# A change to a kernel

A Trainium2 kernel in raw Bass. Each change is traced through the code before it is run; then its result is given, and at the end why.

## The inputs

From the reference program:

~~~python
kernel_name = 'mk_xattn_ffn_d1_seqx_r2_1e09b0'
~~~

The reference program's inputs, by name, type and shape:

~~~text
x: float32 [32, 512, 512]
ctx_1024: float32 [32, 512, 512]
L0_xattn_igate_w: float32 [8, 1536]
L0_xattn_igate_b: float32 [8]
L0_xattn_fgate_w: float32 [8, 1536]
L0_xattn_fgate_b: float32 [8]
L0_xattn_out_w: float32 [512]
L0_ffn_attn_mask: bool [2048, 2048]
L0_ffn_Wg: float32 [512, 16]
L0_ffn_Wq: float32 [16, 512, 64]
L0_ffn_bq: float32 [16, 64]
L0_ffn_Wkv: float32 [16, 512, 128]
L0_ffn_bkv: float32 [16, 128]
L0_ffn_Wo: float32 [16, 64, 512]
L0_ffn_bo: float32 [512]
L0_ffn_ln_g: float32 [512]
L0_ffn_ln_b: float32 [512]
~~~

## The kernel

This version passes the check below. Parts that the changes do not touch are left out, as marked.

~~~python
from contextlib import ExitStack
import concourse.bass as bass
from concourse import mybir
ALU = mybir.AluOpType
ACT = mybir.ActivationFunctionType
AX = mybir.AxisListType
F32 = mybir.dt.float32
BF16 = mybir.dt.bfloat16
P = 128
MASKED = -1.0e30
LOWEST = -3.0e38
LN_EPS = 1e-5
DEN_EPS = 1e-6
class Rings:
    def __init__(self, steps, chunks):
        self.steps, self.chunks = steps, chunks
        self.transposed, self.small = {}, {}
        for g in steps:
            for kind, G in (("ctx", g + 8), ("hat", g + 8), ("x1", g - 3)):
                if 0 <= G < chunks:
                    self.transposed[kind, G] = len(self.transposed) + 1
            for slot in range(3):
                key = self.gate_key(g, slot)
                if key is not None:
                    self.small[key] = len(self.small) + 1
    def gate_key(self, g, slot):
        kind = (("gates", "columns", "logits"), ("cumsum", "g_rows", None), ("m_columns", None, None),
                ("rows", "router", None))[g % 4][slot]
        n = {"router": g // 4 - 1, "logits": g // 4 - 2}.get(kind, g // 4 + 1)
        return (kind, n) if kind and 0 <= n < self.chunks // 4 else None
def inner(G):
    return G - G // 4
def outer(G):
    return G + 1 - (G + 1) // 4
def log_at(G, kind):
    base = 3 * G - (G + 3) // 4
    if G % 4:
        return base + 1 + ("inter", 0, 1).index(kind)
    return base + 1 + kind
def after(eng, sem, value):
    if value > 0:
        eng.wait_ge(sem, value)
def recurrence_stage(nc, scope, nb, args, x1_dram, keep):
    x, ctx, consts, gate_w, gate_b, out_w, wg = args
    logits_all, rstd_all, moments = keep
    S, E = x.shape[1:]
    NC, KC, NH = S // P, E // P, 8
    DH = E // NH
    V = DH + 1
    NE = logits_all.shape[2]
    NG = 2 * NH
    GC = NG + NH
    CHUNKS = nb * NC
    AHEAD, BEHIND = 13, 5
    XR, CR, TR, HR, VR, NR = 20, 14, 9, 3, 3, 4
    steps = range(-AHEAD, CHUNKS + BEHIND)
    order = Rings(steps, CHUNKS)
    def sb(name, shape, dt=F32):
        return scope.enter_context(nc.sbuf_tensor("rec_" + name, shape, dt))
    def psum(name):
        return scope.enter_context(nc.psum_tensor("rec_" + name, [P, 4 * P], F32))
    def sem(name):
        return scope.enter_context(nc.semaphore("rec_" + name))
    xr = sb("x_ring", [P, XR, E])
    cin = sb("ctx_ring", [P, CR, E])
    xh = sb("x_hat", [P, HR, E])
    qt = sb("q_t", [P, TR, KC, P])
# ... lines 68 to 72 left out
    em = [sb(f"em{i}", [P, KC, P]) for i in range(2)]
# ... lines 74 to 85 left out
    sel_g = sb("sel_g", [P, 2, KC, P], BF16)
    sel_m = sb("sel_m", [P, 2, KC, P], BF16)
    sel_q = sb("sel_q", [P, 2, KC, P], BF16)
# ... lines 89 to 103 left out
    lnf = sb("ln_f", [P, NC, NH])
    negf = sb("neg_f", [P, NC, NH])
    logf = sb("log_f", [P, NC, NH])
    cums = sb("cums", [P, NC, NH])
    gm = sb("gm", [P, 2, NC, NH])
    rest1 = sb("rest1", [P, 2, NC, NH])
    mrow = sb("m_rows", [NH, S])
    floor = sb("floor", [NH, S])
    exarg = sb("ex_arg", [P, 2, NC, NH])
    ex = [sb(f"ex{p}", [P, 2, NC, NH]) for p in range(2)]
    rin = sb("rows_in", [P, NC, 2, 4, NH], BF16)
    rows = [sb(f"rows{p}", [P, S], BF16) for p in range(2)]
    xstat = sb("x_stat", [P, 2, 6])
    xagg = sb("x_agg", [P, 4, 2])
    xve = sb("x_ve", [P, 2])
    xrn = sb("x_rn", [P, 4, 2])
    ystat = sb("y_stat", [P, 2, 6])
    yve = sb("y_ve", [P, NC])
    dab = sb("den_abs", [P, 2, NH])
    den = sb("den", [P, 2, NH])
    dsq = sb("den_sq", [P, 2, NH])
    ssum = sb("ssum", [P, 2, NH])
    harg = sb("harg", [P, 2, NH])
    hrs = sb("hrs", [P, 2, NH])
    l_ps = psum("l_ps")
    s_ps = [psum(f"s_ps{e}") for e in range(2)]
    o_ps = [psum(f"o_ps{e}") for e in range(2)]
    u_ps = psum("u_ps")
    tp_ps = psum("tp_ps")
    sm_ps = psum("sm_ps")
    x_in = [sem(f"x_in{i}") for i in range(8)]
    c_in = [sem(f"c_in{i}") for i in range(8)]
    x1_st = [sem(f"x1_st{i}") for i in range(4)]
    const_in, setup, link_s, mean_set, means = sem("const_in"), sem("setup"), sem("setup_link"), sem("mean_set"), sem("means")
    pool_set = sem("pool_set")
    x_link, x_var, x_ve, x_pow, x_rs = sem("x_link"), sem("x_var"), sem("x_ve_done"), sem("x_pow"), sem("x_rs")
    x_hat = sem("x_hat_done")
    tp_full, tp_read = sem("tp_full"), sem("tp_read")
    sm_full, sm_read = sem("sm_full"), sem("sm_read")
    abs_done, exp_done, ln_done, logf_done = sem("abs_done"), sem("exp_done"), sem("ln_done"), sem("logf_done")
    negf_done, negm_done = sem("negf_done"), sem("negm_done")
    part0, rest0, part1, rin_done = sem("part0"), sem("rest0"), sem("part1"), sem("rin_done")
    ex_done = sem("ex_done")
    v1_done, kw_done, qe_done, dec_done = sem("v1_done"), sem("kw_done"), sem("qe_done"), sem("dec_done")
    l_full, l_read, s_full, c_done = sem("l_full"), sem("l_read"), sem("s_full"), sem("c_done")
    o_full, o_read, u_full, st_done = sem("o_full"), sem("o_read"), sem("u_full"), sem("st_done")
    dab_done, den_done, dsq_done, sq_done = sem("dab_done"), sem("den_done"), sem("dsq_done"), sem("sq_done")
    ssum_done, harg_done = sem("ssum_done"), sem("harg_done")
    hrs_done, hn_done, hw_done, x1_done = sem("hrs_done"), sem("hn_done"), sem("hw_done"), sem("x1_done")
    y_link, y_var, y_ve, y_rs = sem("y_link"), sem("y_var"), sem("y_ve_done"), sem("y_rs")
    NLOADS = 9
    def valid(G):
        return 0 <= G < CHUNKS
    def dram_tile(t, G):
        return t[G // NC, G % NC * P:(G % NC + 1) * P, :]
    def small(eng, sig, key, step=0):
        after(eng, sig, order.small[key] + step)
    block = scope.enter_context(nc.Block())
    @block.sync
    def _(sp):
        for dst, src in ((ident[:], consts[0]), (triu[:], consts[1]), (ones[:], consts[2]), (gw_in[:], gate_w),
                         (gbias[:], gate_b), (w8[:], out_w), (wr[:], wg),
                         (kt[:].rearrange("p t k s -> p (t k s)")[:, 0:16 * P], consts[4:20].rearrange("n p f -> p n f")),
                         (qt[:].rearrange("p t k s -> p (t k s)")[:, 0:5 * P], consts[20:25].rearrange("n p f -> p n f"))):
            sp.dma_start(dst, src).then_inc(const_in, 16)
        def load_x(G):
            after(sp, x_var, G - 7)
            if G >= XR:
                sp.wait_ge(x1_st[G % 4], 16 * ((G - XR) // 4 + 1))
                sp.wait_ge(y_var, G - XR + 1)
                sp.wait_ge(tp_full, order.transposed["x1", G - XR])
            sp.dma_start(xr[:, G % XR, :], dram_tile(x, G)).then_inc(x_in[G % 8], 16)
        def load_ctx(G):
            old = G - CR
            if G >= 8:
                sp.wait_ge(tp_full, order.transposed["ctx", G - 8])
            after(sp, v1_done, old + 1)
            if old >= 0:
                sp.wait_ge(kw_done, outer(old))
            sp.dma_start(cin[:, G % CR, :], dram_tile(ctx, G)).then_inc(c_in[G % 8], 16)
        def store(G):
            sp.wait_ge(x1_done, G + 1)
            after(sp, x1_st[G % 4], 16 * (G // 4))
            sp.dma_start(dram_tile(x1_dram, G), xr[:, G % XR, :]).then_inc(x1_st[G % 4], 16)
        for g in steps:
            if valid(g + 13):
                load_x(g + 13)
            if valid(g + 12):
                load_ctx(g + 12)
            if valid(g - 3):
                store(g - 3)
        for i in range(4):
            sp.wait_ge(x1_st[i], 16 * (CHUNKS // 4))
    @block.gpsimd
    def _(pool):
        nc.gpsimd.memset(mean_w[:], 1.0 / E).then_inc(mean_set, 1)
        nc.gpsimd.memset(v1[:], 1.0)
        for p in range(2):
            nc.gpsimd.memset(rows[p][:], 0.0)
        nc.gpsimd.memset(rin[:], 0.0)
        nc.gpsimd.memset(deps[:], (DH * LN_EPS) ** 0.5 * DEN_EPS)
        nc.gpsimd.memset(leps[:], LN_EPS)
        nc.gpsimd.memset(floor[:], LOWEST)
        nc.gpsimd.memset(mhalf[:], -0.5).then_inc(pool_set, 1)
        pool.wait_ge(pool_set, 1)
        pool.wait_ge(setup, 1)
        def weigh_keys(G):
            n, c = divmod(G, NC)
            pool.wait_ge(ex_done, n + 1)
            if outer(G) > 2:
                pool.wait_ge(u_full, outer(G) - 2)
            pool.wait_ge(c_in[G % 8], 16 * (G // 8 + 1))
            w = ex[n % 2][:, 0, c, :].unsqueeze(2).broadcast_to([P, NH, DH])
            nc.gpsimd.tensor_tensor(kw[:, outer(G) % 2], cin[:, G % CR, :].rearrange("p (h d) -> p h d", h=NH), w,
                                    ALU.mult).then_inc(kw_done, 1)
        def values(G):
            n, c = divmod(G, NC)
            small(pool, sm_read, ("columns", n))
            if G >= VR:
                pool.wait_ge(o_full, G - VR + 1)
                pool.wait_ge(u_full, outer(G - VR))
            pool.wait_ge(c_in[G % 8], 16 * (G // 8 + 1))
            mean = gates[n % 2][:, c, NG:GC].unsqueeze(2).broadcast_to([P, NH, DH])
            nc.gpsimd.tensor_tensor(v1[:, G % VR, :, 0:DH], cin[:, G % CR, :].rearrange("p (h d) -> p h d", h=NH), mean,
                                    ALU.subtract).then_inc(v1_done, 1)
        def input_scales(G):
            i = G % 4
            pool.wait_ge(x_ve, G // 2 + 1)
            after(pool, x_hat, G - 2)
            nc.gpsimd.tensor_tensor(xrn[:, i:i + 2, 0], xve[:], mhalf[:, 0:2], ALU.pow).then_inc(x_pow, 1)
        def head_scales(G):
            pool.wait_ge(dsq_done, G + 1)
            pool.wait_ge(ssum_done, G + 1)
            nc.gpsimd.tensor_tensor(harg[:, G % 2], dsq[:, G % 2], ssum[:, G % 2], ALU.add).then_inc(harg_done, 1)
            pool.wait_ge(harg_done, G + 1)
            after(pool, hn_done, G - 1)
            nc.gpsimd.tensor_tensor(hrs[:, G % 2], harg[:, G % 2], mhalf[:], ALU.pow).then_inc(hrs_done, 1)
        def log_forget(n):
            pool.wait_ge(ln_done, n + 1)
            pool.wait_ge(negf_done, n + 1)
            if n:
                small(pool, sm_full, ("cumsum", n - 1))
            nc.gpsimd.tensor_tensor(logf[:], negf[:], lnf[:], ALU.add).then_inc(logf_done, 1)
        def first_rest(n):
            pool.wait_ge(part0, n + 1)
            nc.gpsimd.tensor_tensor(rest1[:], gm[:], rin[:, :, :, 0, :].rearrange("p c a h -> p a c h"), ALU.subtract
                                    ).then_inc(rest0, 1)
        def second_rest(n):
            pool.wait_ge(part1, n + 1)
            nc.gpsimd.tensor_tensor(rin[:, :, :, 2, :], rest1[:].rearrange("p a c h -> p c a h"), rin[:, :, :, 1, :],
                                    ALU.subtract).then_inc(rin_done, 1)
        def out_weights(G):
            h = hn[G % 2][:].rearrange("p h d -> p (h d)")
            pool.wait_ge(hn_done, G + 1)
            nc.gpsimd.tensor_tensor(h, h, w8[:], ALU.mult).then_inc(hw_done, 1)
        def token_scales(n):
            pool.wait_ge(y_ve, n + 1)
            nc.gpsimd.tensor_tensor(rstd_all[:, :, n], yve[:], mhalf[:, 0:NC], ALU.pow).then_inc(y_rs, 1)
        for g in steps:
# ... lines 263 to 279 left out
            if 0 <= n < nb and g % 4 == 2:
                first_rest(n)
        pool.wait_ge(y_rs, nb)
    @block.tensor
    def _(pe):
# ... lines 285 to 288 left out
        mm.then_inc(means, 1)
        pe.wait_ge(setup, 1)
        pe.wait_ge(pool_set, 1)
        def turn(src, key):
            after(pe, tp_read, order.transposed[key] - 1)
            for k in range(KC):
                mm = nc.tensor.transpose(tp_ps[:, k * P:(k + 1) * P], src[:, k * P:(k + 1) * P], ident[:])
            mm.then_inc(tp_full, 1)
        def turn_ctx(G):
            pe.wait_ge(c_in[G % 8], 16 * (G // 8 + 1))
            turn(cin[:, G % CR, :], ("ctx", G))
        def turn_hat(G):
            pe.wait_ge(x_hat, G + 1)
            turn(xh[:, G % HR, :], ("hat", G))
        def turn_x1(G):
            pe.wait_ge(x1_done, G + 1)
            turn(xr[:, G % XR, :], ("x1", G))
# ... lines 306 to 348 left out
                mm = nc.tensor.transpose(sm_ps[:, 0:P], lsb[:], ident[:])
            mm.then_inc(sm_full, 1)
        def scores(g):
            t = g % TR
            pe.wait_ge(tp_read, order.transposed["hat", g])
            after(pe, c_done, 2 * g)
            for k in range(KC):
                for e in range(2):
                    r = slice(DH * e, DH * (e + 1))
                    mm = nc.tensor.matmul(s_ps[e][:, k * P:(k + 1) * P], kt[r, t, k, :], qt[r, t, k, :],
                                          start=True, stop=True)
            mm.then_inc(s_full, 1)
        def log_inter(G):
            n, c = divmod(G, NC)
            small(pe, sm_read, ("rows", n))
            after(pe, l_read, log_at(G, "inter") - 1)
            src = rows[n % 2]
            for k in range(KC):
                o = l_ps[:, k * P:(k + 1) * P]
                nc.tensor.matmul(o, sel_q[:, 0, k, :], src[:, c * P:(c + 1) * P], start=(k == 0), stop=False)
                mm = nc.tensor.matmul(o, sel_q[:, 1, k, :], src[:, c * P - 1:c * P].broadcast_to([P, P]),
                                      start=False, stop=(k == KC - 1))
            mm.then_inc(l_full, 1)
        def log_decay(G, e):
            n, c = divmod(G, NC)
            small(pe, sm_read, ("rows", n))
            after(pe, l_read, log_at(G, e) - 1)
            cols = rows[n % 2][:, c * P:(c + 1) * P]
            nc.tensor.matmul(l_ps[:], ident_bf[:], mask_bf[:].rearrange("p k s -> p (k s)"), start=True, stop=False)
            nc.tensor.matmul(l_ps[:], cols, sel_g[:, e].rearrange("p k s -> p (k s)"), start=False, stop=False)
            for k in range(KC):
                mm = nc.tensor.matmul(l_ps[:, k * P:(k + 1) * P], sel_m[:, e, k, :], cols, start=False, stop=(k == KC - 1))
            mm.then_inc(l_full, 1)
        def products(g):
            c = g % NC
            pe.wait_ge(v1_done, g + 1)
            after(pe, o_read, 2 * g)
            if c > 0:
                pe.wait_ge(qe_done, inner(g))
                pe.wait_ge(st_done, outer(g - 1))
                for k in range(KC):
                    for s in range(0, P, DH):
                        for e in range(2):
                            r = slice(DH * e, DH * (e + 1))
                            nc.tensor.matmul(o_ps[e][s:s + DH, k * V:(k + 1) * V], qe[g % 2][r, k, s:s + DH],
                                             state[r, k, :], start=(k == 0), stop=False)
            for e in range(2):
                pe.wait_ge(c_done, 2 * g + e + 1)
                for k in range(KC):
                    for s in range(0, P, DH):
                        mm = nc.tensor.matmul(o_ps[e][s:s + DH, k * V:(k + 1) * V], cmat[e][:, k, s:s + DH],
                                              v1[:, g % VR, 2 * k + e, :], start=(c == 0),
                                              stop=(c == 0 or k == KC - 1))
            mm.then_inc(o_full, 1)
        def updates(g):
            pe.wait_ge(kw_done, outer(g))
            after(pe, st_done, outer(g) - 1)
            for k in range(KC):
                for e in range(2):
                    h = 2 * k + e
                    mm = nc.tensor.matmul(u_ps[DH * e:DH * (e + 1), k * V:(k + 1) * V], kw[:, outer(g) % 2, h, :],
                                          v1[:, g % VR, h, :], start=True, stop=True)
            mm.then_inc(u_full, 1)
        for g in steps:
            last, early = g % 4 == 3, g % 2 == 0
            if valid(g) and g % 4:
                scores(g)
            if valid(g + 8):
                turn_ctx(g + 8)
            if valid(g + 1) and not last:
                log_inter(g + 1)
            if order.gate_key(g, 0) and early:
                gate_group(order.gate_key(g, 0))
            if valid(g):
                products(g)
            if order.gate_key(g, 0) and not early:
                gate_group(order.gate_key(g, 0))
            if valid(g + 8) and last:
                turn_hat(g + 8)
            if valid(g + 1) and last:
                scores(g + 1)
            if valid(g + 1):
# ... lines 431 to 446 left out
    def _(act):
        nc.scalar.preload_act_table_set("natural_log_exp_and_others")
        act.wait_ge(setup, 1)
        act.wait_ge(pool_set, 1)
        def put(dst, kind, G, scale=1.0):
            act.wait_ge(tp_full, order.transposed[kind, G])
            nc.scalar.activation(dst.rearrange("p k s -> p (k s)"), tp_ps[:], ACT.Copy, scale=scale).then_inc(tp_read, 1)
        def put_ctx(G):
            after(act, s_full, G - TR + 1)
            put(kt[:, G % TR], "ctx", G)
        def put_hat(G):
            after(act, s_full, G - TR + 1)
            if G - TR > 0:
                act.wait_ge(qe_done, inner(G - TR))
            put(qt[:, G % TR], "hat", G, DH ** -0.5)
        def put_x1(G):
            after(act, sm_full, order.small["router", G // NC - 1] if G >= NC else 0)
            put(yt[:, G % NC], "x1", G)
        def exponential(G, kind, dst):
            act.wait_ge(l_full, log_at(G, kind))
            nc.scalar.activation(dst[:].rearrange("p k s -> p (k s)"), l_ps[:], ACT.Exp).then_inc(l_read, 1)
        def inter_weights(G):
            if G >= 2:
                after(act, qe_done, inner(G - 2))
                after(act, dec_done, 2 * ((G - 2) // 4) + min((G - 2) % 4, 2))
            exponential(G, "inter", em[G % 2])
        def decay(g):
            after(act, st_done, outer(g - 1))
            act.wait_ge(l_read, log_at(g, "inter"))
            for k in range(KC):
                ins = nc.scalar.activation(decayed[:, k, :], state[:, k, :], ACT.Copy, scale=em[g % 2][:, k, P - 1:P])
            ins.then_inc(dec_done, 1)
        def decay_matrix(G, e):
            after(act, c_done, 2 * (G - 1) + e + 1)
            exponential(G, e, dmat[e])
        def numerators(g):
            act.wait_ge(o_full, g + 1)
            if g >= NR:
                act.wait_ge(hn_done, g - NR + 1)
            for e in range(2):
                nc.scalar.activation(num[:, g % NR].rearrange("p (k e) d -> p e k d", e=2)[:, e],
                                     o_ps[e][:, 0:KC * V].rearrange("p (k d) -> p k d", k=KC), ACT.Copy
                                     ).then_inc(o_read, 1)
        def sum_sizes(G):
            act.wait_ge(o_read, 2 * G + 2)
            after(act, den_done, G - 1)
            nc.scalar.activation(dab[:, G % 2], num[:, G % NR, :, DH], ACT.Abs).then_inc(dab_done, 1)
        def squares(G):
            act.wait_ge(o_read, 2 * G + 2)
            after(act, ssum_done, G)
            nc.scalar.activation(sq[:], num[:, G % NR, :, 0:DH], ACT.Square).then_inc(sq_done, 1)
        def denominators(G):
            act.wait_ge(den_done, G + 1)
            after(act, harg_done, G - 1)
            nc.scalar.activation(dsq[:, G % 2], den[:, G % 2], ACT.Square, bias=deps[:, 0:1], scale=(DH * LN_EPS) ** 0.5
                                 ).then_inc(dsq_done, 1)
        def input_variances(G):
            act.wait_ge(x_var, G + 2)
            after(act, x_pow, G // 2)
            nc.scalar.activation(xve[:], xagg[:, G % 4:G % 4 + 2, 1], ACT.Identity, bias=leps[:, 0:1]).then_inc(x_ve, 1)
        def token_variances(n):
            act.wait_ge(y_var, NC * (n + 1))
            after(act, y_rs, n)
            nc.scalar.activation(yve[:], moments[:, n, :, 1], ACT.Identity, bias=leps[:, 0:1]).then_inc(y_ve, 1)
        def parts(n, i):
            if i == 0:
                act.wait_ge(negm_done, n + 1)
                if n:
                    small(act, sm_full, ("rows", n - 1))
                nc.scalar.activation(rin[:, :, :, 0, :], gm[:].rearrange("p a c h -> p c a h"), ACT.Copy).then_inc(part0, 1)
            else:
                act.wait_ge(rest0, n + 1)
                nc.scalar.activation(rin[:, :, :, 1, :], rest1[:].rearrange("p a c h -> p c a h"), ACT.Copy
                                     ).then_inc(part1, 1)
        def normalise(G):
            act.wait_ge(x_rs, G // 2 + 1)
            if G >= HR:
                act.wait_ge(tp_full, order.transposed["hat", G - HR])
            nc.scalar.activation(xh[:, G % HR, :], xr[:, G % XR, :], ACT.Identity, bias=xrn[:, G % 4, 1:2],
                                 scale=xrn[:, G % 4, 0:1]).then_inc(x_hat, 1)
        def log_sigmoid(n):
            small(act, sm_read, ("columns", n))
            after(act, logf_done, n)
            nc.scalar.activation(negf[:], gates[n % 2][:, :, NH:NG], ACT.Relu, scale=-1.0).then_inc(negf_done, 1)
            nc.scalar.activation(absf[:], gates[n % 2][:, :, NH:NG], ACT.Abs).then_inc(abs_done, 1)
            act.wait_ge(abs_done, n + 1)
            nc.scalar.activation(lnf[:], absf[:], ACT.Exp, scale=-1.0).then_inc(exp_done, 1)
            act.wait_ge(exp_done, n + 1)
            nc.scalar.activation(lnf[:], lnf[:], ACT.Ln, bias=1.0).then_inc(ln_done, 1)
        def gate_weights(n):
            small(act, sm_read, ("m_columns", n))
            if n >= 2:
                act.wait_ge(den_done, NC * (n - 1))
                act.wait_ge(kw_done, 3 * (n - 1))
            nc.scalar.activation(ex[n % 2][:], exarg[:], ACT.Exp).then_inc(ex_done, 1)
        for g in steps:
            n = g // 4 + 1
# ... lines 544 to 580 left out
    def _(dve):
        vec = nc.vector
        k = [0]
        def link(ins):
            k[0] += 1
            ins.then_inc(link_s, 1)
            dve.wait_ge(link_s, k[0])
        raw = kt[:].rearrange("p t k s -> p (t k s)")
# ... lines 589 to 595 left out
        vec.tensor_copy(gk[:, :, NG:GC], more[:, 4 * P:4 * P + KC * NH].rearrange("p (k h) -> p k h", k=KC))
        vec.tensor_scalar(gq[:, :, 0:NG], gw_in[:, 0], DH ** 0.5, None, ALU.mult)
        vec.tensor_scalar(w8[:], w8[:], DH ** 0.5, None, ALU.mult)
        vec.tensor_copy(ident_bf[:], ident[:])
        vec.tensor_copy(mask_bf[:], more[:, 0:P].unsqueeze(1).broadcast_to([P, KC, P]))
        vec.tensor_copy(sel_g[:].rearrange(flat2), raw[:, 0:8 * P])
        vec.tensor_copy(sel_m[:].rearrange(flat2), raw[:, 8 * P:16 * P])
        m4 = raw[:, 8 * P:16 * P].rearrange("p (e k s) -> p e k s", e=2, k=KC)
        for e in range(2):
            o = slice(DH * e, DH * (e + 1))
            vec.tensor_copy(sel_q[:, 0, :, o], m4[:, e, :, o])
            vec.tensor_scalar(sel_q[:, 1, :, o], m4[:, e, :, o], -1.0, None, ALU.mult)
        vec.memset(state[:], 0.0)
        dve.wait_ge(means, 1)
        vec.tensor_tensor(wrc[:, :, 0:NE], wr[:], sm_ps[:, 0:NE].unsqueeze(1).broadcast_to([P, KC, NE]), ALU.subtract
                          ).then_inc(setup, 1)
        dve.wait_ge(setup, 1)
        dve.wait_ge(pool_set, 1)
        def weigh(g, e):
            dve.wait_ge(s_full, g + 1)
            dve.wait_ge(l_read, log_at(g, e))
            if g:
                dve.wait_ge(o_full, g)
            vec.tensor_tensor(cmat[e][:].rearrange("p k s -> p (k s)"), s_ps[e][:],
                              dmat[e][:].rearrange("p k s -> p (k s)"), ALU.mult).then_inc(c_done, 1)
        def inter_queries(G):
            dve.wait_ge(l_read, log_at(G, "inter"))
            if G >= 2:
                dve.wait_ge(o_full, G - 1)
            vec.tensor_tensor(qe[G % 2][:], qt[:, G % TR], em[G % 2][:], ALU.mult).then_inc(qe_done, 1)
        def advance(g):
            c = g % NC
            up = u_ps[:, 0:KC * V].rearrange("p (k d) -> p k d", k=KC)
            dve.wait_ge(u_full, outer(g))
            if c == 0:
                vec.tensor_copy(state[:], up).then_inc(st_done, 1)
            else:
                dve.wait_ge(dec_done, 2 * (g // 4) + c)
                vec.tensor_tensor(state[:], decayed[:], up, ALU.add).then_inc(st_done, 1)
        def peaks(G):
            n, c = divmod(G, NC)
            dve.wait_ge(dab_done, G + 1)
            dve.wait_ge(ex_done, n + 1)
            after(dve, dsq_done, G - 1)
            vec.tensor_tensor(den[:, G % 2], dab[:, G % 2], ex[n % 2][:, 1, c, :], ALU.max).then_inc(den_done, 1)
        def variances(G):
            dve.wait_ge(sq_done, G + 1)
            after(dve, harg_done, G - 1)
            vec.tensor_reduce(ssum[:, G % 2], sq[:], AX.X, ALU.add).then_inc(ssum_done, 1)
        def head_norm(G):
            dve.wait_ge(hrs_done, G + 1)
            after(dve, x1_done, G - 1)
            vec.tensor_tensor(hn[G % 2][:], num[:, G % NR, :, 0:DH],
                              hrs[:, G % 2].unsqueeze(2).broadcast_to([P, NH, DH]), ALU.mult).then_inc(hn_done, 1)
        def input_moments(G):
            dve.wait_ge(x_in[G % 8], 16 * (G // 8 + 1))
            if G >= 4:
                dve.wait_ge(x_rs, G // 2 - 1)
            vec.bn_stats(xstat[:, G % 2, :], xr[:, G % XR, :]).then_inc(x_link, 1)
            dve.wait_ge(x_link, G + 1)
            vec.bn_aggr(xagg[:, G % 4, :], xstat[:, G % 2, :]).then_inc(x_var, 1)
        def input_offsets(G):
            i = G % 4
            dve.wait_ge(x_pow, G // 2 + 1)
            vec.tensor_scalar(xrn[:, i, 1:2], xagg[:, i, 0:1], xrn[:, i, 0:1], -1.0, ALU.mult, ALU.mult)
            vec.tensor_scalar(xrn[:, i + 1, 1:2], xagg[:, i + 1, 0:1], xrn[:, i + 1, 0:1], -1.0, ALU.mult, ALU.mult
                              ).then_inc(x_rs, 1)
        def residual(G):
            x1 = xr[:, G % XR, :]
            dve.wait_ge(hw_done, G + 1)
            vec.tensor_tensor(x1, x1, hn[G % 2][:].rearrange("p h d -> p (h d)"), ALU.add).then_inc(x1_done, 1)
        def token_moments(G):
            dve.wait_ge(x1_done, G + 1)
            vec.bn_stats(ystat[:, G % 2, :], xr[:, G % XR, :]).then_inc(y_link, 1)
            dve.wait_ge(y_link, G + 1)
            vec.bn_aggr(moments[:, G // NC, G % NC, :], ystat[:, G % 2, :]).then_inc(y_var, 1)
        flat = "p c h -> p (c h)"
        def gate_step(key):
# ... lines 674 to 676 left out
            if kind == "gates":
                vec.tensor_scalar(gsb[:], sm_ps[:, 0:P], gbias[:, 0:1], None, ALU.add).then_inc(sm_read, 1)
            elif kind == "columns":
                after(dve, v1_done, NC * (n - 1))
                vec.tensor_copy(gates[p][:].rearrange("p c g -> p (c g)"), sm_ps[:, 0:P]).then_inc(sm_read, 1)
            elif kind == "cumsum":
                vec.tensor_copy(cums[:].rearrange(flat), sm_ps[:, 0:NC * NH])
                after(dve, rest0, n)
                vec.tensor_tensor(gm[:, 0], gates[p][:, :, 0:NH], sm_ps[:, 0:NC * NH].rearrange("p (c h) -> p c h", c=NC),
                                  ALU.add).then_inc(sm_read, 1)
            elif kind == "g_rows":
                vec.tensor_tensor_scan(mrow[:], sm_ps[0:NH, :], floor[:], LOWEST, ALU.max, ALU.max
                                       ).then_inc(sm_read, 1)
            elif kind == "m_columns":
                small(dve, sm_read, ("cumsum", n))
# ... lines 692 to 694 left out
                vec.tensor_tensor(exarg[:, 0], gm[:, 0], mcol[:, 1], ALU.subtract)
                vec.tensor_tensor(exarg[:, 1], cums[:], mcol[:, 0], ALU.subtract).then_inc(sm_read, 1)
            elif kind == "rows":
                vec.tensor_copy(rows[p][0:64, :], sm_ps[0:64, 0:256].bitcast(BF16)).then_inc(sm_read, 1)
            elif kind == "router":
                vec.tensor_copy(lsb[:], sm_ps[:, 0:P]).then_inc(sm_read, 1)
            elif kind == "logits":
                vec.tensor_copy(logits_all[:, :, :, n],
                                sm_ps[:, 0:P].rearrange("p (c h) -> p c h", c=NC)[:, :, 0:NE]).then_inc(sm_read, 1)
        for g in steps:
            if valid(g):
# ... lines 706 to 738 left out
    def __init__(self, NB, S, E, NE, DH):
        self.NB, self.S, self.E, self.NE, self.DH = NB, S, E, NE, DH
        self.TOP = NB // NE
        self.PK = NE * self.TOP
        self.G = P // NB
        self.NC = S // P
        self.T = P // self.G
        self.KC = E // P
        assert self.PK == NB and self.TOP == 2 and self.T % 8 == 0
def expert_stage(nc, scope, z, keep, x1_dram, wqkv, bqkv, wo_in, vecs, consts, tables, gather, prepared, vall, att):
# ... lines 749 to 752 left out
    W3, DH, KC, NE, NC, NB = 3 * z.DH, z.DH, z.KC, z.NE, z.NC, z.NB
    UNITS, RING, EARLY = NE * NC, 6, 6
    K = 4 * NE
    NI = NB + 1 + NC
    def sb(name, shape, dt=F32):
        return scope.enter_context(nc.sbuf_tensor("exp_" + name, shape, dt))
    def psum(name):
        return scope.enter_context(nc.psum_tensor("exp_" + name, [P, 4 * P], F32))
    def sem(name):
        return scope.enter_context(nc.semaphore("exp_" + name))
# ... lines 763 to 774 left out
    bias = sb("bqkv", [P, NE, W3])
# ... lines 776 to 808 left out
    def _(sp):
        def weights(g):
            sp.dma_start(w[:, 4 * g:4 * g + 4], wqkv[:, 4 * g:4 * g + 4]).then_inc(w_in[g], 16)
# ... lines 812 to 815 left out
        weights(1)
        sp.dma_start(bias[:], bqkv).then_inc(b_in, 16)
        sp.wait_ge(rows_in[1], 32)
        weights(2)
# ... lines 820 to 830 left out
        def fetch(m):
            c, h = divmod(m, NE)
            if h == 0:
                pool.wait_ge(rowid_done, c + 1)
            if m >= RING:
                pool.wait_ge(transposed, m - RING + 1)
            for i in range(2):
                nc.gpsimd.indirect_dma_start(
                    xg[m % RING][:, i, :], None, x1_rows,
                    bass.IndirectOffsetOnAxis(ap=rowid[:, c, h, i:i + 1], axis=0)).then_inc(rows_in[m % RING], 16)
        def products(m):
            pool.wait_ge(q_read, m + 1)
            if m >= 4:
                pool.wait_ge(att_done, m - 3)
            q = qk[m % 4][:, :, 0:DH].unsqueeze(2).broadcast_to([P, 2, 2, DH])
            k = qk[m % 4][:, :, DH:2 * DH].unsqueeze(1).broadcast_to([P, 2, 2, DH])
            nc.gpsimd.tensor_tensor(prod[m % 4][:].rearrange("p (i j) d -> p i j d", i=2), q, k, ALU.mult
                                    ).then_inc(prod_done, 1)
# ... lines 849 to 854 left out
    def _(pe):
        pe.wait_ge(mean_set, 1)
        def weight_means(h):
            pe.wait_ge(w_in[h // 4], 16)
            if h >= 2:
                pe.wait_ge(mean_read, h - 1)
            for k in range(KC):
                mm = nc.tensor.matmul(m_ps[h % 2][:, 0:W3], mean[:], w[:, h, k, :], start=(k == 0), stop=(k == KC - 1))
            mm.then_inc(mean_full, 1)
        def transposes(m):
            pe.wait_ge(rows_in[m % RING], 32 * (m // RING + 1))
            if m >= 2:
                pe.wait_ge(evicted, 2 * (m - 1))
            for i in range(2):
                for k in range(KC):
                    mm = nc.tensor.transpose(t_ps[m % 2][i][:, k * P:(k + 1) * P], xg[m % RING][:, i, k * P:(k + 1) * P],
                                             ident[:])
            mm.then_inc(transposed, 1)
        def projections(m):
            c, h = divmod(m, NE)
            pe.wait_ge(evicted, 2 * (m + 1))
            pe.wait_ge(centred, h + 1)
            if m >= 2:
                pe.wait_ge(q_read, m - 1)
            for i in range(2):
                for k in range(KC):
                    mm = nc.tensor.matmul(q_ps[m % 2][:, i * W3:(i + 1) * W3], gt[m % 2][:, i, k, :], w[:, h, k, :],
                                          start=(k == 0), stop=(k == KC - 1))
            mm.then_inc(q_full, 1)
        at = ident[:].rearrange("p (b j t) -> p b j t", j=4, t=4)
        def by_row(where, table):
            for c in range(NC):
                for j in range(4):
                    mm = nc.tensor.matmul(m_ps[0][32 * j:32 * j + 32, P * where + 32 * c:P * where + 32 * c + 32],
                                          table(c),
                                          at[:, :, j], start=True, stop=True)
            return mm
# ... lines 892 to 894 left out
        for m in range(UNITS + 1):
# ... lines 896 to 907 left out
            if m == 52:
                pe.wait_ge(out_in, 64)
                nc.tensor.matmul(m_ps[1][:, 0:KC], mean[:], bo[:], start=True, stop=True).then_inc(bo_full, 1)
            if m > 0:
                projections(m - 1)
# ... lines 913 to 915 left out
        pe.wait_ge(peak_done, 1)
        nc.tensor.matmul(m_ps[1][:, 0:K], mxb[:], ident[0:K, 0:K], start=True, stop=True).then_inc(peak_full, 1)
        pe.wait_ge(att_exp, 1)
        nc.tensor.matmul(t_ps[0][0][:, 0:NC * K], ones[:], att[:].rearrange("p c k -> p (c k)"),
                         start=True, stop=True).then_inc(sum_full, 1)
    @block.scalar
    def _(act):
        def router_exp(c):
            act.wait_ge(shifted, c + 1)
            nc.scalar.activation(probs_all[:, c], probs_all[:, c], ACT.Exp).then_inc(exp_done, 1)
        def copy_means(h):
            act.wait_ge(mean_full, h + 1)
            nc.scalar.activation(wm[:, h, :], m_ps[h % 2][:, 0:W3], ACT.Copy).then_inc(mean_read, 1)
        def evict(m):
            act.wait_ge(transposed, m + 1)
            if m >= 2:
                act.wait_ge(q_full, m - 1)
            for i in range(2):
                nc.scalar.activation(gt[m % 2][:, i].rearrange("p k s -> p (k s)"), t_ps[m % 2][i][:], ACT.Copy
                                     ).then_inc(evicted, 1)
# ... lines 936 to 955 left out
        act.wait_ge(att_shifted, 1)
        nc.scalar.activation(att[:], att[:], ACT.Exp, scale=DH ** -0.5).then_inc(att_exp, 1)
    @block.vector
    def _(dve):
        vec = nc.vector
        n = [0]
        def link(ins):
            n[0] += 1
            ins.then_inc(link_s, 1)
            dve.wait_ge(link_s, n[0])
        full = [P, NE, NB]
        iota = iotab[:, 0:NB].unsqueeze(1).broadcast_to(full)
        base = iotab[:, NB:NB + 1]
        def matches(src, value):
            link(vec.tensor_tensor(eq[:], src, value[:].unsqueeze(2).broadcast_to(full), ALU.is_equal))
        def numbered():
            link(vec.tensor_tensor(eq[:], eq[:], iota, ALU.mult))
# ... lines 973 to 1018 left out
        def centre(h):
            dve.wait_ge(mean_read, h + 1)
            vec.tensor_tensor(w[:, h], w[:, h], wm[:, h].unsqueeze(1).broadcast_to([P, KC, W3]), ALU.subtract
                              ).then_inc(centred, 1)
        def read(m):
            c, h = divmod(m, NE)
            dve.wait_ge(q_full, m + 1)
            if m >= 4:
                dve.wait_ge(prod_done, m - 3)
            for i in range(2):
                rs = rsel[:, c, h, i:i + 1]
                vec.scalar_tensor_tensor(vall[:, c, h, i, :], q_ps[m % 2][:, i * W3 + 2 * DH:(i + 1) * W3], rs,
                                         bias[:, h, 2 * DH:], ALU.mult, ALU.add)
                ins = vec.scalar_tensor_tensor(qk[m % 4][:, i, :], q_ps[m % 2][:, i * W3:i * W3 + 2 * DH], rs,
                                               bias[:, h, 0:2 * DH], ALU.mult, ALU.add)
            ins.then_inc(q_read, 1)
        def logits(m):
            c, h = divmod(m, NE)
            dve.wait_ge(prod_done, m + 1)
            vec.tensor_reduce(att[:, c, 4 * h:4 * h + 4], prod[m % 4][:], AX.X, ALU.add).then_inc(att_done, 1)
# ... lines 1039 to 1086 left out
def output_stage(nc, scope, z, x1_dram, out, prepared, scatter_tables, vall, att, spare):
    colv, sgs, epsv, tokid, ident, centres = scatter_tables
    wo, lg, lb, bo = prepared
    DH, E, NE, NC, NB, KC = z.DH, z.E, z.NE, z.NC, z.NB, z.KC
    HP = NE // 2
    POS = 64
    PIECES = 2 * KC * z.S // POS
    TILES = z.S // 4
    HALVES = TILES // 4
    XR, ZR, LEAD, BEHIND = 5, 8, 18, 6
    def sb(name, shape, dt=F32):
        return scope.enter_context(nc.sbuf_tensor("out_" + name, shape, dt))
    def psum(name):
        return scope.enter_context(nc.psum_tensor("out_" + name, [P, 4 * P], F32))
    def sem(name):
        return scope.enter_context(nc.semaphore("out_" + name))
# ... lines 1103 to 1137 left out
        def load(H):
            r = H % XR
            if H >= XR:
                sp.wait_ge(o_st[r], 64 * (H // XR))
            elif H == XR - 1:
                sp.wait_ge(av_done, 4)
            for j in range(4):
                sp.dma_start(xt[r][j * NB:(j + 1) * NB], x_view[H, j]).then_inc(x_in[r], 16)
# ... lines 1146 to 1195 left out
    def sums_ahead(T):
        return 4 + sum(1 for t in range(max(T - 2, 0)) if t % 32 in (0, 4, 8, 12) and t // 32 + 1 < NC)
    def projected(u):
        return z_ps if u < 8 and u % 2 else p_ps
    @block.scalar
    def _(act):
        nc.scalar.activation(g_ps[:], lg[:], ACT.Copy).then_inc(gain_set, 1)
        def put_sums(k):
            c, n = divmod(k, 4)
            q, i = divmod(n, 2)
            act.wait_ge(at_full, k + 1)
            if c >= 2:
                act.wait_ge(p_full, 16 * (c - 1))
            nc.scalar.activation(avt[c % 2][:, 4 * q:4 * q + 4, i, :], r_ps[:].rearrange("p (h b) -> p h b", h=4), ACT.Copy
                                 ).then_inc(at_read, 1)
        def put_projection(u):
            S, piece = divmod(u, 8)
            g, k = divmod(piece, KC)
            act.wait_ge(p_full, u + 1)
            if S >= 2:
                act.wait_ge(r_full, 16 * (S - 1))
            for e in range(2):
                nc.scalar.activation(
                    aot[S % 2][:, k].rearrange("p b (h e i) -> p b h e i", e=2, i=2)[:, :, 4 * g:4 * g + 4, e, :],
                    projected(u)[e][:].rearrange("p (h i b) -> p b h i", i=2, b=POS), ACT.Identity,
                    bias=bo[:, k:k + 1]).then_inc(p_read, 1)
        def put_rows(T):
            act.wait_ge(r_full, T + 1)
            if T >= 4:
                act.wait_ge(z_full, T - 3)
            nc.scalar.activation(ao[T % 4], r_ps[:], ACT.Copy, scale=sgs[:, T:T + 1]).then_inc(r_read, 1)
        def mark(T, part):
            H, q = divmod(T, 4)
            i = 4 * (H // 2) + q
            if part == 0:
                after(act, odd_done, i)
                nc.scalar.activation(dist[:], tokid[:], ACT.Abs, bias=colv[:, T:T + 1], scale=-1.0).then_inc(dist_done, 1)
            else:
                act.wait_ge(dist_done, i + 1)
                after(act, z_full, T - 7)
                nc.scalar.activation(odd_hot[:, q, :], dist[:], ACT.Relu, bias=1.0, scale=-1.0).then_inc(odd_done, 1)
        def square(T):
            H, q = divmod(T, 4)
            act.wait_ge(z_read, T + 1)
            act.wait_ge(square_done, T)
            if H >= 3:
                act.wait_ge(ve_done, H - 2)
            nc.scalar.activation(dump[:], zt[T % ZR][:], ACT.Square, scale=E ** -0.5,
                                 accum_out=var[(H + 1) % 3][:, q:q + 1]).then_inc(square_done, 1)
        for n in range(4):
            put_sums(n)
        for T in range(-LEAD, TILES + 1):
# ... lines 1248 to 1256 left out
            U = T + 7 - (T + 3) % 8 + q
# ... lines 1258 to 1260 left out
    def _(pe):
        def sums_by_head(k):
            pe.wait_ge(av_done, k + 1)
            after(pe, at_read, k)
            c, n = divmod(k, 4)
            after(pe, r_read, 32 * (c - 1) + 4 * n + 3 if c else 0)
            for m in range(4):
                by_tile = r_ps[:, m * P:(m + 1) * P].rearrange("p (b t j) -> p b j t", t=4, j=4)
                mm = nc.tensor.transpose(by_tile,
                                         av[k % 2][:, 2 * m:2 * m + 2, :].rearrange("p h d -> p (h d)"), ident[:])
            mm.then_inc(at_full, 1)
        def project(u):
# ... lines 1273 to 1287 left out
            mm.then_inc(p_full, 1)
        def rows(T):
            S, t = divmod(T, 16)
            pe.wait_ge(p_read, 16 * S + 8)
            pe.wait_ge(first_read, 8)
            after(pe, r_read, T)
            pe.wait_ge(at_read, sums_ahead(T))
            for k in range(KC):
                mm = nc.tensor.transpose(r_ps[:, P * k:P * k + P],
                                         aot[S % 2][:, k, 4 * t:4 * t + 4, :].rearrange("p b h -> p (b h)"), ident[:])
            mm.then_inc(r_full, 1)
        def scatter(T):
            pe.wait_ge(r_read, T + 1)
            H, q = divmod(T, 4)
            if H % 2:
                pe.wait_ge(odd_done, 4 * (H // 2) + q + 1)
            else:
                pe.wait_ge(even_done, H // 2 + 1)
            hot = odd_hot if H % 2 else even_hot
            after(pe, z_read, T - 1)
            nc.tensor.matmul(z_ps[T % 2][:], hot[:, q, :], ao[T % 4], start=True, stop=True).then_inc(z_full, 1)
# ... lines 1309 to 1321 left out
        vec = nc.vector
# ... lines 1323 to 1336 left out
        def put_projection(u):
            g, k = divmod(u, KC)
            dve.wait_ge(p_full, u + 1)
            for e in range(2):
                vec.tensor_scalar(
                    aot[0][:, k].rearrange("p b (h e i) -> p b h e i", e=2, i=2)[:, :, 4 * g:4 * g + 4, e, :],
                    projected(u)[e][:].rearrange("p (h i b) -> p b h i", i=2, b=POS), bo[:, k:k + 1], None, ALU.add
                    ).then_inc(first_read, 1)
        def mark(H):
            full = [P, 4, P]
            if H >= 2:
                dve.wait_ge(z_full, 4 * (H - 1))
            vec.tensor_tensor(even_hot[:], tokid[:].unsqueeze(1).broadcast_to(full),
                              colv[:, 4 * H:4 * H + 4].unsqueeze(2).broadcast_to(full), ALU.is_equal).then_inc(even_done, 1)
        def add(T):
            H, q = divmod(T, 4)
            if q == 0:
                dve.wait_ge(x_in[H % XR], 64 * (H // XR + 1))
            after(dve, zg_done, T - ZR + 1)
            after(dve, square_done, T - ZR + 1)
            dve.wait_ge(z_full, T + 1)
            vec.scalar_tensor_tensor(zt[T % ZR][:], xt[H % XR][:, q, :], centres[:, T:T + 1], z_ps[T % 2][:],
                                     ALU.subtract, ALU.add).then_inc(z_read, 1)
        def scale(T):
            dve.wait_ge(z_read, T + 1)
            after(dve, out_done, T - 1)
            vec.tensor_tensor(zg_ps[T % 2][:], zt[T % ZR][:], g_ps[:], ALU.mult).then_inc(zg_done, 1)
        def finish(T):
            H, q = divmod(T, 4)
            x1 = xt[H % XR][:, q, :]
            dve.wait_ge(rs_done, H + 1)
            dve.wait_ge(xb_done, T + 1)
            dve.wait_ge(zg_done, T + 1)
            vec.scalar_tensor_tensor(x1, zg_ps[T % 2][:], rs[(H + 1) % 3][:, q:q + 1], x1, ALU.mult, ALU.add
                                     ).then_inc(out_done, 1)
# ... lines 1372 to 1386 left out
def program(nc, x, ctx, consts, gate_w, gate_b, out_w, wg, wqkv, bqkv, wo_in, vecs, out, x1_dram):
    NB, S, E = x.shape
    NE = wqkv.shape[1]
    z = Shapes(NB, S, E, NE, wqkv.shape[3] // 3)
    with ExitStack() as kept:
        def sb(name, shape, dt=F32):
            return kept.enter_context(nc.sbuf_tensor(name, shape, dt))
# ... lines 1394 to 1401 left out
        with ExitStack() as scope:
            gather = (scope.enter_context(nc.sbuf_tensor("rowid", [P, z.NC, NE, 2], mybir.dt.uint32)),
                      scope.enter_context(nc.sbuf_tensor("rsel", [P, z.NC, NE, 2], F32)))
# ... lines 1405 to 1430 left out
def gate_layout(igate_w, fgate_w):
    import numpy as np
    w = np.concatenate([igate_w, fgate_w], 0)
    return np.ascontiguousarray(w.reshape(16, 3, 4, 128).transpose(3, 1, 2, 0))
def gate_bias_layout(igate_b, fgate_b):
    import numpy as np
    b = np.concatenate([igate_b, fgate_b, np.zeros(16, igate_b.dtype)])
    return np.ascontiguousarray(np.tile(b, 4).reshape(128, 1))
def kernel(**inputs):
# ... lines 1440 to 1443 left out
    rows = lambda v: np.ascontiguousarray(np.broadcast_to(v, (P,) + v.shape))
    wg, wq, wkv, wo = a["L0_ffn_Wg"], a["L0_ffn_Wq"], a["L0_ffn_Wkv"], a["L0_ffn_Wo"]
    E, NE = wg.shape
    DH = wq.shape[2]
# ... lines 1448 to 1462 left out
    aps = [nc.dram_tensor(k, v.shape, F32, kind="ExternalInput").ap() for k, v in arrays.items()]
    shape = arrays["in_x"].shape
    out = nc.dram_tensor("out", shape, F32, kind="ExternalOutput").ap()
    x1_dram = nc.dram_tensor("x1_scratch", shape, F32, kind="Internal").ap()
# ... lines 1467 to 1469 left out
~~~

## The check

Each version is built for the chip and then run in the instruction-level simulator with its race detector on. The run must end, and the outputs must be finite and agree with the reference within bounds. A version can fail by a data race, a semaphore race, a deadlock, NaN or inf, wrong values, a read of memory that it has not written, or a refusal by the build. The simulator fills memory that was never written with NaN and refuses most reads of bytes that still belong to an earlier tile.

## Change 1, to the kernel above

~~~diff
--- before.py
+++ after.py
@@ -52,7 +52,7 @@
     GC = NG + NH
     CHUNKS = nb * NC
     AHEAD, BEHIND = 13, 5
-    XR, CR, TR, HR, VR, NR = 20, 14, 9, 3, 3, 4
+    XR, CR, TR, HR, VR, NR = 17, 12, 9, 3, 3, 4
     steps = range(-AHEAD, CHUNKS + BEHIND)
     order = Rings(steps, CHUNKS)
     def sb(name, shape, dt=F32):
@@ -113,6 +113,9 @@
     ex = [sb(f"ex{p}", [P, 2, NC, NH]) for p in range(2)]
     rin = sb("rows_in", [P, NC, 2, 4, NH], BF16)
     rows = [sb(f"rows{p}", [P, S], BF16) for p in range(2)]
+    ends = sb("ends", [P, KC, NC - 1])
+    key_rows = sb("key_rows", [P, NH, S - P], BF16)
+    query_rows = sb("query_rows", [P, NH, S - P], BF16)
     xstat = sb("x_stat", [P, 2, 6])
     xagg = sb("x_agg", [P, 4, 2])
     xve = sb("x_ve", [P, 2])
@@ -136,6 +139,8 @@
     x1_st = [sem(f"x1_st{i}") for i in range(4)]
     const_in, setup, link_s, mean_set, means = sem("const_in"), sem("setup"), sem("setup_link"), sem("mean_set"), sem("means")
     pool_set = sem("pool_set")
+    ends_full, ends_done = sem("ends_full"), sem("ends_done")
+    spread_in = [sem(f"spread_in{p}") for p in range(2)]
     x_link, x_var, x_ve, x_pow, x_rs = sem("x_link"), sem("x_var"), sem("x_ve_done"), sem("x_pow"), sem("x_rs")
     x_hat = sem("x_hat_done")
     tp_full, tp_read = sem("tp_full"), sem("tp_read")
@@ -181,6 +186,13 @@
             if old >= 0:
                 sp.wait_ge(kw_done, outer(old))
             sp.dma_start(cin[:, G % CR, :], dram_tile(ctx, G)).then_inc(c_in[G % 8], 16)
+        def spread_rows(n):
+            small(sp, sm_read, ("rows", n))
+            if n >= 2:
+                sp.wait_ge(l_full, log_at(NC * (n - 2) + NC - 1, 1))
+            o, src = DH * (n % 2), rows[n % 2]
+            sp.dma_start(key_rows[o:o + 4], src[0:32, P:S]).then_inc(spread_in[n % 2], 16)
+            sp.dma_start(query_rows[o + 4:o + 8], src[32:64, P:S]).then_inc(spread_in[n % 2], 16)
         def store(G):
             sp.wait_ge(x1_done, G + 1)
             after(sp, x1_st[G % 4], 16 * (G // 4))
@@ -190,6 +202,8 @@
                 load_x(g + 13)
             if valid(g + 12):
                 load_ctx(g + 12)
+            if 0 <= g // 4 + 1 < nb and g % 4 == 3:
+                spread_rows(g // 4 + 1)
             if valid(g - 3):
                 store(g - 3)
         for i in range(4):
@@ -201,6 +215,10 @@
         for p in range(2):
             nc.gpsimd.memset(rows[p][:], 0.0)
         nc.gpsimd.memset(rin[:], 0.0)
+        for t in (key_rows, query_rows):
+            nc.gpsimd.memset(t[:], 0.0)
+            for p in range(2):
+                nc.gpsimd.memset(t[DH * p:DH * p + 8], 1.0)
         nc.gpsimd.memset(deps[:], (DH * LN_EPS) ** 0.5 * DEN_EPS)
         nc.gpsimd.memset(leps[:], LN_EPS)
         nc.gpsimd.memset(floor[:], LOWEST)
@@ -358,6 +376,14 @@
                     mm = nc.tensor.matmul(s_ps[e][:, k * P:(k + 1) * P], kt[r, t, k, :], qt[r, t, k, :],
                                           start=True, stop=True)
             mm.then_inc(s_full, 1)
+        def chunk_ends(n):
+            small(pe, sm_read, ("rows", n))
+            after(pe, ends_done, n)
+            for k in range(KC):
+                o = KC * V + k * (NC - 1)
+                mm = nc.tensor.matmul(u_ps[:, o:o + NC - 1], sel_q[:, 1, k, :], rows[n % 2][:, P - 1:S - P:P],
+                                      start=True, stop=True)
+            mm.then_inc(ends_full, 1)
         def log_inter(G):
             n, c = divmod(G, NC)
             small(pe, sm_read, ("rows", n))
@@ -365,9 +391,7 @@
             src = rows[n % 2]
             for k in range(KC):
                 o = l_ps[:, k * P:(k + 1) * P]
-                nc.tensor.matmul(o, sel_q[:, 0, k, :], src[:, c * P:(c + 1) * P], start=(k == 0), stop=False)
-                mm = nc.tensor.matmul(o, sel_q[:, 1, k, :], src[:, c * P - 1:c * P].broadcast_to([P, P]),
-                                      start=False, stop=(k == KC - 1))
+                mm = nc.tensor.matmul(o, sel_q[:, 0, k, :], src[:, c * P:(c + 1) * P], start=True, stop=True)
             mm.then_inc(l_full, 1)
         def log_decay(G, e):
             n, c = divmod(G, NC)
@@ -375,9 +399,17 @@
             after(pe, l_read, log_at(G, e) - 1)
             cols = rows[n % 2][:, c * P:(c + 1) * P]
             nc.tensor.matmul(l_ps[:], ident_bf[:], mask_bf[:].rearrange("p k s -> p (k s)"), start=True, stop=False)
-            nc.tensor.matmul(l_ps[:], cols, sel_g[:, e].rearrange("p k s -> p (k s)"), start=False, stop=False)
-            for k in range(KC):
-                mm = nc.tensor.matmul(l_ps[:, k * P:(k + 1) * P], sel_m[:, e, k, :], cols, start=False, stop=(k == KC - 1))
+            if c == 0:
+                nc.tensor.matmul(l_ps[:], cols, sel_g[:, e].rearrange("p k s -> p (k s)"), start=False, stop=False)
+                for k in range(KC):
+                    mm = nc.tensor.matmul(l_ps[:, k * P:(k + 1) * P], sel_m[:, e, k, :], cols, start=False,
+                                          stop=(k == KC - 1))
+            else:
+                pe.wait_ge(spread_in[n % 2], 32 * (n // 2 + 1))
+                r, s = slice(DH * (n % 2), DH * (n % 2 + 1)), slice((c - 1) * P, c * P)
+                for k in range(KC):
+                    mm = nc.tensor.matmul(l_ps[:, k * P:(k + 1) * P], key_rows[r, 2 * k + e, s], query_rows[r, 2 * k + e, s],
+                                          start=False, stop=(k == KC - 1))
             mm.then_inc(l_full, 1)
         def products(g):
             c = g % NC
@@ -415,6 +447,8 @@
                 scores(g)
             if valid(g + 8):
                 turn_ctx(g + 8)
+            if valid(g + 1) and g % 4 == 0:
+                chunk_ends(g // 4)
             if valid(g + 1) and not last:
                 log_inter(g + 1)
             if order.gate_key(g, 0) and early:
@@ -469,7 +503,16 @@
             if G >= 2:
                 after(act, qe_done, inner(G - 2))
                 after(act, dec_done, 2 * ((G - 2) // 4) + min((G - 2) % 4, 2))
-            exponential(G, "inter", em[G % 2])
+            if G % NC == 1:
+                act.wait_ge(ends_full, G // NC + 1)
+                nc.scalar.activation(ends[:].rearrange("p k c -> p (k c)"), u_ps[:, KC * V:KC * V + KC * (NC - 1)], ACT.Copy
+                                     ).then_inc(ends_done, 1)
+                act.wait_ge(ends_done, G // NC + 1)
+            act.wait_ge(l_full, log_at(G, "inter"))
+            c = G % NC - 1
+            for k in range(KC):
+                ins = nc.scalar.activation(em[G % 2][:, k, :], l_ps[:, k * P:(k + 1) * P], ACT.Exp, bias=ends[:, k, c:c + 1])
+            ins.then_inc(l_read, 1)
         def decay(g):
             after(act, st_done, outer(g - 1))
             act.wait_ge(l_read, log_at(g, "inter"))
~~~

### Trace

1. The hunks, in order:
 - Ring depths: `XR` 20 to 17, `CR` 14 to 12. This touches `xr`, `cin`, `load_x`, `load_ctx`, `store` and all `% XR` and `% CR` indices.
 - New SBUF: `ends` [P, KC, NC-1] F32, and `key_rows` and `query_rows` [P, NH, S-P] BF16.
 - New semaphores: `ends_full`, `ends_done`, `spread_in[0..1]`.
 - SP: `spread_rows(n)`, two SBUF-to-SBUF DMAs, called at `g % 4 == 3` between `load_ctx` and `store`.
 - Pool: memsets of both new row buffers, before `pool_set`.
 - PE: `chunk_ends(n)` writes `u_ps` from column KC*V, called at `g % 4 == 0`.
 - PE: `log_inter` keeps one matmul per k, with start and stop both true.
 - PE: for c > 0, `log_decay` uses `key_rows` and `query_rows` after a `spread_in` wait.
 - ACT: `inter_weights` copies `u_ps` to `ends` when c is 1, then runs four Exp with bias from `ends`.

2. Sizes. `assert self.PK == NB and self.TOP == 2` gives NB = 2*NE. The output stage loads `xt[r][j * NB:(j + 1) * NB]` for j in 0..3, which fits 128 partitions with NB = 32. `dram_tile` uses NC = S // P, `g // 4` groups chunks by 4, and `mrow` of width S meets `sm_ps[0:NH, :]` of width 512, so NC = 4. `E = KC*P` with four k blocks in a 512-wide bank gives E = 512, KC = 4, DH = 64, V = 65. CHUNKS is then 128, and in any case far above 17.

3. Ring `xr`, depth 17. The reuse guard is `if G >= XR: sp.wait_ge(x1_st[G % 4], 16 * ((G - XR) // 4 + 1))`. The store that frees the slot is `store(G - XR)`, which signals `x1_st[(G - XR) % 4]`. Are the two indices the same semaphore? With 20, G and G-20 agree modulo 4: G = 20 waits for `x1_st[0]` >= 16, set by store(0). With 17 they differ: G = 17 waits for `x1_st[1]` >= 16, while slot 0 is freed by store(0) on `x1_st[0]`.

4. Who raises `x1_st[1]` to 16? The printed increments of `x1_st` are all in `store`, and residue 1 is first raised by store(1). The SP loop runs `load_x(g + 13)`, `load_ctx(g + 12)`, the spread, then `store(g - 3)`.
 - g = 3: load_x(16), where 16 >= 17 is false, so no wait. Then load_ctx(15), spread_rows(1), store(0). `x1_st[0]` becomes 16.
 - g = 4: load_x(17) waits for `x1_st[1]` >= 16*(0//4+1) = 16. store(1) is issued at the end of this same trip, after the wait.
 
 The SP queue executes the wait before it can reach store(1), and no other engine stores x1 in the printed code. `x1_st[1]` is 0 and stays 0.

5. Could the wait be met by anything else? The semaphores are made by `x1_st = [sem(f"x1_st{i}") for i in range(4)]`, fresh per index, and the constants use `const_in`. Pool, PE, ACT and DVE never name `x1_st` in printed lines; the omitted ones are mostly step dispatch. The guard of the old depth was reachable: load_x(20) at g = 7 came four trips after store(0). The new one is a self-block on one queue, independent of timing. SP stops with x loaded only to chunk 16 and ctx to 15; DVE then waits in `input_moments(17)` for `x_in[1]` >= 48, which never comes.

6. Ring `cin`, depth 12. load_ctx(12) at g = 0 needs `tp_full` for ctx 4, `v1_done` >= 1 and `kw_done` >= outer(0) = 1. turn_ctx(4) is PE work of g = -4. values(0) and weigh_keys(0) wait for the gates of group 0 and for loaded chunks, none of them ctx 12. load_ctx(15) at g = 3 needs kw_done >= outer(3) = 3, which is chunks 0, 1 and 2; chunk 3 has no key weighting. These waits also cover both readers of the slot, with `tp_full` for the transpose. No semaphore is indexed by CR, so the fault of step 3 does not repeat here.

7. spread_rows. n = 0 comes at g = -1, after `small(sp, sm_read, ("rows", 0))`. Destination [4, 8, 384] against source [32, 384] is 12288 elements on both sides; the setup DMA into `qt` already pairs a 2-D side with a 3-D one. Partitions advance only in dim 0 on both sides. Each group raises `spread_in[n % 2]` by 32, and PE waits for `32 * (n // 2 + 1)`: 32 for n = 0 and 1, 64 for n = 2. Group 2 additionally waits for `l_full` at log_at(3, 1), the last reader of group 0's half. Both transfers must finish before 32 is reached, so the shared count hides neither.

8. First writes of the new rows. Pool zeroes all 128 partitions, then sets 0..7 and 64..71 to 1.0. Do those memsets precede the DMAs? The SP chain goes through `sm_read` of rows 0, raised by DVE after `dve.wait_ge(pool_set, 1)`. The last memset carries `pool_set`; the overlapping memsets touch the same partitions on the same Q7 core, so each core runs them in its own order. Operands of the matmul start at partition 0 or 64 with 64 rows, both bf16, and column slices 0..383 stay inside S-P. Keys occupy rows 0..3 with ones in 4..7 and queries the reverse, a sum of two outer products.

9. `u_ps` use. Columns 260..271 lie within 512. `chunk_ends(n)` with start=True clears the bank's bits, but `updates` writes are single start/stop products, so nothing is left accumulating. Is the bank busy with DVE? At g = 4 the last read was advance(2), and PE's products(3) waited for `st_done` outer(2) = 3. Then ACT reads the ends under `ends_full`. Is PE's updates(g) write ordered after that read? `updates` waits only for `kw_done` and `st_done`; `log_decay(g + 1, 0)` does wait for `l_read` of the inter Exp, issued after `ends_done`. The place of `updates` in the loop is in lines left out, so a bank conflict stays open, not shown.

10. `inter_weights(1)`: ends_full >= 1, copy, ends_done >= 1, then Exp with `ends[:, k, 0:1]`. For G = 3 the column is 2. Only the last Exp increments `l_read`; ScalarE is strict FIFO and the count per G stays one, matching `log_at`. Column c-1 of `rows[:, P-1:S-P:P]` gives 127, 255, 383, the previous chunk ends.

11. Space: the new tensors take 6144 + 6144 + 48 bytes per partition, and the rings free 3*2048 + 2*2048 = 10240. Net growth is about 2.1 KB; the total cannot be formed from printed allocations.

12. Ranking. The block in steps 3 to 5 happens on every schedule at SP trip g = 4. The possible bank conflict at g = 0 would be earlier, but no printed line establishes it. The forecast is a hang: SP waits at load_x(17) for a store that it would itself issue later.

Verdict before the run: it deadlocks (chance of passing: 3 in 100).

### Result

The version failed with a data race.

~~~text
RaceCondition: Single-core race (core 0)
WRITE(rec_key_rows) without proper synchronization with prior op WRITE(rec_key_rows) which is Pool instruction #10, but this WRITE is only synchronized with Pool instructions through #4.
Prior Instruction I-1639 :  PL Memset out=[dt.bfloat16@rec_key_rows_set:[[3072, 128], [1, 3072]]] mode=Const constant=0 
Current Instruction I-1640 :  PL Memset out=[dt.bfloat16@rec_key_rows_set:[[3072, 8], [1, 3072]]] mode=Const constant=16256 
~~~

## Trying a fix

Pool's memset I-1639 zeroes all 128 partitions of `rec_key_rows`; its next memset, I-1640, writes 1.0 (16256, bf16) over the first 8. The prior write is Pool #10, while the later one is synchronized only through #4. The added loop `for t in (key_rows, query_rows):` issues both with no completion wait between; `pool_set` is raised only afterwards. `query_rows` has the same slip. The zero fills need a counted semaphore and a Pool wait before the ones. Splitting the ranges would start memsets at partitions 8 and 72, so the wait is the simpler cure. The hang of steps 3 to 5 is also real: with `XR` 17, `load_x(17)` waits for `x1_st[1]`, while `store(0)` raises `x1_st[0]`. Its index must be `(G - XR) % 4`.

~~~diff
--- before.py
+++ after.py
@@ -142,4 +142,5 @@
     ends_full, ends_done = sem("ends_full"), sem("ends_done")
     spread_in = [sem(f"spread_in{p}") for p in range(2)]
+    spread_set = sem("spread_set")
     x_link, x_var, x_ve, x_pow, x_rs = sem("x_link"), sem("x_var"), sem("x_ve_done"), sem("x_pow"), sem("x_rs")
     x_hat = sem("x_hat_done")
@@ -175,5 +176,5 @@
             after(sp, x_var, G - 7)
             if G >= XR:
-                sp.wait_ge(x1_st[G % 4], 16 * ((G - XR) // 4 + 1))
+                sp.wait_ge(x1_st[(G - XR) % 4], 16 * ((G - XR) // 4 + 1))
                 sp.wait_ge(y_var, G - XR + 1)
                 sp.wait_ge(tp_full, order.transposed["x1", G - XR])
@@ -217,5 +218,7 @@
         nc.gpsimd.memset(rin[:], 0.0)
         for t in (key_rows, query_rows):
-            nc.gpsimd.memset(t[:], 0.0)
+            nc.gpsimd.memset(t[:], 0.0).then_inc(spread_set, 1)
+        pool.wait_ge(spread_set, 2)
+        for t in (key_rows, query_rows):
             for p in range(2):
                 nc.gpsimd.memset(t[DH * p:DH * p + 8], 1.0)
~~~

Two zero fills raise `spread_set` to 2 before any ones are written, so both overlapping pairs are ordered. At SP trip g, `load_x(g + 13)` now waits for `store(g - 4)`, issued one trip earlier, so that wait cannot block itself. One semaphore is added and no SBUF. Remaining risks are left-out dispatch order around `token_moments`, which could still make the 17-deep ring block, and the shared `u_ps` bank between `chunk_ends` and `updates`. A pass is more likely than not. Chance of passing: 77 in 100.

The patched version failed with a data race.

~~~text
RaceCondition: Serialization hazard (Pool instruction with Q7 core 0 writing SBUF partitions 64-79 then Pool instruction with Q7 core 4 writing SBUF partitions 64-79): the earlier instruction is Pool instruction #15 and engine Pool is only synchronized with Pool instructions through #11 when the current instruction issues; two Q7 cores both reading, or both writing, the same 16 SBUF partitions at the same time can corrupt data and hang the Pool engine (seen on trn2 hardware). Make the Pool engine wait for the earlier instruction's completion before it issues the current one.
Earlier instruction:
I-1645 :  PL Memset out=[dt.bfloat16@rec_query_rows_set+196608:[[3072, 8], [1, 3072]]] mode=Const constant=16256 
Current instruction:
I-1646 :  PL Memset out=[dt.float32@rec_den_eps_set:[[1, 128], [1, 1]]] mode=Const constant=853102432 
~~~

### A second try, on top of the first

The overlap race on `rec_key_rows` is gone; a second hazard that it hid now shows. I-1645, Pool #15, sets eight partitions of `rec_query_rows` from partition 64. Q7 cores are counted from the operand's start partition, so core 0 writes 64-79. I-1646, the 128-partition memset of `deps`, gives partitions 64-79 to core 4. Pool is synchronized only through #11, the second zero fill, because the four ones fills, #12 to #15, raise nothing. The key fill from 64 has the same exposure to `deps`. The four fills all use core 0 and no two of them write the same bytes, so they need no wait among themselves. Pool must wait for all four before `deps`: each raises `spread_set`, two zeros plus four ones making 6. Later Pool work is already behind `pool_set`.

~~~diff
--- before.py
+++ after.py
@@ -222,5 +222,6 @@
         for t in (key_rows, query_rows):
             for p in range(2):
-                nc.gpsimd.memset(t[DH * p:DH * p + 8], 1.0)
+                nc.gpsimd.memset(t[DH * p:DH * p + 8], 1.0).then_inc(spread_set, 1)
+        pool.wait_ge(spread_set, 6)
         nc.gpsimd.memset(deps[:], (DH * LN_EPS) ** 0.5 * DEN_EPS)
         nc.gpsimd.memset(leps[:], LN_EPS)
~~~

The wait for 6 counts exactly two zero fills and four ones fills, so no partition-64 fill is in flight when `deps` issues. It can be met by Pool's own earlier instructions and adds no buffer or semaphore. The setup hazards should be closed. The main loop has not been shown to run yet: the left-out order around the 17-deep ring and the `u_ps` bank shared by `chunk_ends` and `updates` remain the chief risks. Chance of passing: 77 in 100.

The patched version passed the check.

The last run confirms that the Pool setup and the whole kernel pass with both waits; the patched version was not run on a chip. The waits cure both hazards and give up the overlap of fills with `deps`. "Pool must wait for all four before `deps`" overstates: only the two fills from partition 64 change cores. Counting `query_rows`' last fill alone would do. "Later Pool work is already behind `pool_set`" is too wide: the memsets of `leps`, `floor` and `mhalf` issue before Pool waits for `pool_set`, and it is the new wait for 6 that orders them after the fills. No run tested the `(G - XR) % 4` hunk alone.

## Why change 1 failed

The first message's rule is that queue order on Pool does not order two writes to the same bytes. The second's covers even different buffers: two Q7 cores must not both read, or both write, the same 16 partitions at once. Before the change, every setup memset had its own buffer and started at partition 0.

A chip could be harmed (not run). The Trainium skill says consecutive Pool instructions are no barrier between cores. A late zero from core 4 would erase key ones in rows 68 to 71, which odd groups multiply.

The trace in hindsight. Step 8 went wrong: "the overlapping memsets touch the same partitions on the same Q7 core, so each core runs them in its own order." It did not count cores from the second operand's start partition. `DH * p` is 64 for p = 1, which sets core 0 against core 4. In the pair that the first message names, I-1639 and I-1640, both memsets start at partition 0, so there the cores are the same, and the check asks for a wait all the same. It also took per-core order as enough, though the code marks same-engine dependences with semaphores, as in `pool.wait_ge(harg_done, G + 1)`. It compared only overlapping memsets, and so missed the next one, on `deps`.

The hang of steps 3 to 5 stands on recount. No run reached it, because the memset race was reported first. The patched version does not have it, since it waits on `x1_st[(G - XR) % 4]`. Step 12 ranked the hang first only because step 8 had dismissed a fault in Pool's setup.

To carry over. When a change fills a buffer on Pool and then overwrites part of it on Pool, look for a wait between the two writes, and count the Q7 cores from each operand's own start partition before calling them the same core. Count them for the neighbouring Pool instructions too, even when they write other buffers.
